# A change to a kernel

A Trainium2 kernel in Tile for eight cores. Each change is traced through the code before it is run; then its result is given, and at the end why.

## The inputs

From the reference program:

~~~python
kernel_name = 'mk_seq_postln_d1_jaxref_r8_15ba76'
_drawn_inputs = setup_float32
def setup_float32(seed: int=0):
    np.random.seed(seed)
    _w = jnp.asarray
    def _L0_attn_setup():
        import jax, jax.numpy as jnp
        import numpy as np
        D_MODEL = 256
        N_HEADS = 16
        SEQ_LEN = 256
        BATCH = 2
        BIAS_MAX = 8.0
        def alibi_bias(n_heads, seq_len, dtype):
            pos = jnp.arange(1 - seq_len, 1, dtype=dtype)
            m = jnp.arange(1, n_heads + 1, dtype=dtype) * (BIAS_MAX / n_heads)
            slopes = 1.0 / 2.0 ** m
            return pos[None, :] * slopes[:, None]
        key = jax.random.key(0)
        k1, k2, k3 = jax.random.split(key, 3)
        s = 1.0 / np.sqrt(D_MODEL)
        x = jax.random.normal(k1, (BATCH, SEQ_LEN, D_MODEL), dtype=jnp.float32)
        Wqkv = jax.random.normal(k2, (3 * D_MODEL, D_MODEL), dtype=jnp.float32) * s
        b_qkv = jnp.zeros((3 * D_MODEL,), dtype=jnp.float32)
        Wout = jax.random.normal(k3, (D_MODEL, D_MODEL), dtype=jnp.float32) * s
        b_out = jnp.zeros((D_MODEL,), dtype=jnp.float32)
        return {'x': x, 'Wqkv': Wqkv, 'b_qkv': b_qkv, 'Wout': Wout, 'b_out': b_out}
    _L0_attn_in = _L0_attn_setup()
    def _L0_ffn_setup():
        import jax, jax.numpy as jnp
        import numpy as np
        TOP_K = 8
        key = jax.random.key(0)
        k0, k1, k2, k3, k4 = jax.random.split(key, 5)
        B, S, H = (1, 128, 256)
        E, I = (64, 96)
        return {'hidden_states': jax.random.normal(k0, (B, S, H), dtype=jnp.float32), 'gate_w': jax.random.normal(k1, (E, H), dtype=jnp.float32) * 0.02, 'w1': jax.random.normal(k2, (E, H, I), dtype=jnp.float32) * 0.02, 'w3': jax.random.normal(k3, (E, H, I), dtype=jnp.float32) * 0.02, 'w2': jax.random.normal(k4, (E, I, H), dtype=jnp.float32) * 0.02}
    _L0_ffn_in = _L0_ffn_setup()
    _d = {'L0_attn_x': _L0_attn_in['x'], 'L0_attn_Wqkv': _L0_attn_in['Wqkv'], 'L0_attn_b_qkv': _L0_attn_in['b_qkv'], 'L0_attn_Wout': _L0_attn_in['Wout'], 'L0_attn_b_out': _L0_attn_in['b_out'], 'L0_ffn_gate_w': _L0_ffn_in['gate_w'], 'L0_ffn_w1': _L0_ffn_in['w1'], 'L0_ffn_w3': _L0_ffn_in['w3'], 'L0_ffn_w2': _L0_ffn_in['w2']}
    _x0 = _d['L0_attn_x']
    _d['L0_attn_x'] = jax.random.normal(jax.random.fold_in(jax.random.key(0), 1), (2, 512, 256), dtype=_x0.dtype)
    del _x0
    return _d
def setup_float32(seed=0):
    import zlib
    import numpy as np
    out = dict(_drawn_inputs(seed))
    spreads = {'L0_attn_b_qkv': (0.0, 0.1), 'L0_attn_b_out': (0.0, 0.1)}
    factors = {'L0_ffn_gate_w': 8.0, 'L0_ffn_w1': 8.0, 'L0_ffn_w3': 8.0, 'L0_ffn_w2': 8.0}
    for name, (base, spread) in spreads.items():
        noise = np.random.default_rng([zlib.crc32(name.encode()), seed]).standard_normal(out[name].shape)
        drawn = base * np.exp(spread * noise) if base else spread * noise
        out[name] = jnp.asarray(drawn.astype(out[name].dtype))
    for name, factor in factors.items():
        out[name] = (out[name] * factor).astype(out[name].dtype)
    return out
def setup_inputs():
    return {k: jnp.asarray(v).astype(jnp.bfloat16) for k, v in setup_float32(0).items()}
~~~

## The kernel

This version passes the check below.

~~~python
from contextlib import ExitStack
import numpy as np
import ml_dtypes
from concourse import mybir
import concourse.bass as bass
AF = mybir.ActivationFunctionType
ALU = mybir.AluOpType
AX = mybir.AxisListType
BF = mybir.dt.bfloat16
F32 = mybir.dt.float32
I32 = mybir.dt.int32
GROUPS = [list(range(8))]
BHEADS = 8
LIM = 67.0
STEP = 8.0
PIECES = [(0, 3), (1, 2)]
BLK = [[(0, 0, 64, 0), (1, 64, 32, 32), (2, 96, 32, 32), (3, 128, 32, 32)], [(0, 0, 64, 0), (1, 64, 64, 0), (2, 128, 32, 32)]]
DIAG = [[0, 128], [64, 128]]
DEN_MIN = float(np.exp(-64.0))
def input_shard_spec():
    r8 = ("core_a", "core_b", "hbm")
    return {
        "L0_attn_x": ("core_a", None, None),
        "L0_ffn_w1": (r8, None, None),
        "L0_ffn_w3": (r8, None, None),
        "L0_ffn_w2": (r8, None, None),
    }
def _consts():
    bf = ml_dtypes.bfloat16
    slopes = 2.0 ** (-0.5 * (np.arange(16) + 1))
    ident = np.eye(128, dtype=np.float32)
    al = np.zeros((128, 512), np.float32)
    k = np.arange(512)
    for rg in range(4):
        for r, row in enumerate([k % 128, k % 128, k - k % 128, k - k % 128, np.ones(512), np.ones(512)]):
            al[32 * rg + r] = row
    vw = np.ones((128, 4, 16), np.float32)
    for h in range(BHEADS, 16):
        for kt in range(4):
            vw[:, kt, h] = np.exp(slopes[h] * (128 * kt + np.arange(128) - 256))
    p = np.arange(128)
    mp = np.stack([0.25 * ((p // 16) % 2 == 0), 0.25 * ((p // 16) % 2 == 1)], axis=1)
    hind = (p[:, None] // 16 == np.arange(8)[None, :]).astype(np.float32)
    thr = np.tile((4 * (LIM + STEP * np.arange(8))) ** 2, (128, 1))
    stp = np.full((128, 8), -STEP)
    stp[:, 7] = -1e30
    first = np.concatenate([ident, mp, hind, thr, stp, vw.reshape(128, 64)], axis=1).astype(bf)
    perj = np.zeros((4, 128, 384), np.float32)
    slow = np.zeros((4, 128, 1024), np.float32)
    for j in range(4):
        ar = np.zeros((128, 4, 128), np.float32)
        pos = np.concatenate([128 * t + 32 * j + np.arange(32) for t in PIECES[0] + PIECES[1]])
        for h in range(16):
            m, rg, pr = h // 8, (h % 8) // 2, h % 2
            s = slopes[h]
            shi = float(np.float32(s).astype(bf))
            slo = float(np.float32(s - shi).astype(bf))
            off = -s * (pos if h < BHEADS else np.full(128, 256))
            ohi = off.astype(np.float32).astype(bf).astype(np.float64)
            olo = off - ohi
            for r, v in enumerate([shi, slo, shi, slo, ohi, olo]):
                ar[32 * rg + r, 2 * m + pr, :] = v
        mask = (p[:, None] <= 32 * j + np.arange(32)[None, :]).astype(np.float32)
        neg = np.tile(-1e30 * (1 - mask.T), (4, 1))
        perj[j] = np.concatenate([ar[:, 0:2].reshape(128, 256), neg], axis=1)
        for pc in range(2):
            pp = pos[64 * pc + p % 64]
            slow[j, :, 512 * pc:512 * pc + 512] = np.where(k[None, :] > pp[:, None], -1e30, k[None, :] - 256.0)
    shi = np.stack([slopes[2 * i + p // 64] for i in range(8)], axis=1)
    slo = shi - shi.astype(np.float32).astype(bf).astype(np.float64)
    slow = np.concatenate([slow, np.tile(np.concatenate([shi, slo, (1 / vw).reshape(128, 64)], axis=1), (4, 1, 1))], axis=2)
    selx = np.zeros((128, 6, 128), np.float32)
    g = np.arange(768)
    for i in range(4):
        for e in range(8):
            selx[32 * i + e] = (g // 96 == e).reshape(6, 128)
    perm = ident.reshape(128, 4, 32)[:, PIECES[0] + PIECES[1], :].reshape(128, 128)
    return first, np.concatenate([al, perm], axis=1).astype(bf), perj.astype(bf), slow.astype(bf), selx.reshape(128, 768).astype(bf)
def kernel(tc, ins, outs):
    nc = tc.nc
    x = ins["L0_attn_x"]
    wqkv = ins["L0_attn_Wqkv"]
    bqkv = ins["L0_attn_b_qkv"]
    wout = ins["L0_attn_Wout"]
    bout = ins["L0_attn_b_out"]
    gw = ins["L0_ffn_gate_w"]
    w1, w3, w2 = ins["L0_ffn_w1"], ins["L0_ffn_w3"], ins["L0_ffn_w2"]
    out = outs[0]
    c_first, c_al, c_perj, c_slow, c_selx = _consts()
    d_first = nc.inline_tensor(c_first, name="c_first")
    d_al = nc.inline_tensor(c_al, name="c_al")
    d_perj = nc.inline_tensor(c_perj, name="c_perj")
    d_slow = nc.inline_tensor(c_slow, name="c_slow")
    d_selx = nc.inline_tensor(c_selx, name="c_selx")
    ET = mybir.EngineType
    with tc.manual_schedule(engines={ET.PE, ET.Activation, ET.DVE, ET.Pool}), tc.sbuf_pool(name="sb", bufs=1) as sb, tc.sbuf_pool(name="wk", bufs=3) as wk, \
            ExitStack() as tc_stack, ExitStack() as phase:
        psm = tc_stack.enter_context(tc.psum_pool(name="psm", bufs=4))
        pst = phase.enter_context(tc.psum_pool(name="pst", bufs=2))
        def big(shape, dt, name):
            return pst.tile(shape, dt, name=name, tag="big")
        def small(shape, dt, name):
            return psm.tile(shape, dt, name=name, tag="small")
        cst = sb.tile([128, 218], BF, name="cst")
        ident = cst[:, 0:128]
        hind = cst[:, 130:138]
        thr, stp = cst[:, 138:146], cst[:, 146:154]
        vw = cst[:, 154:218].rearrange("p (t h) -> p t h", t=4)
        al = sb.tile([128, 640], BF, name="al")
        wq = sb.tile([128, 6, 256], BF, name="wq")
        xs = sb.tile([128, 4, 256], BF, name="xs")
        xq = sb.tile([128, 256], BF, name="xq")
        cj = sb.tile([128, 384], BF, name="cj")
        ar = cj[:, 0:256].rearrange("p (a c) -> p a c", a=2)
        neg = cj[:, 256:384]
        brow = sb.tile([4, 128], BF, name="brow")
        bvrow = sb.tile([2, 128], BF, name="bvrow")
        wo = sb.tile([128, 2, 256], BF, name="wo")
        bo = sb.tile([128, 256], BF, name="bo")
        gws = sb.tile([64, 256], BF, name="gws")
        w1s = sb.tile([128, 2, 768], BF, name="w1s")
        w3s = sb.tile([128, 2, 768], BF, name="w3s")
        w2s = sb.tile([128, 6, 256], BF, name="w2s")
        selx = sb.tile([128, 6, 128], BF, name="selx")
        zw = sb.tile([128, 512], BF, name="zw")
        warm = sb.tile([128, 1], F32, name="warm")
        nc.vector.memset(zw[:], 0.0)
        nc.vector.memset(warm[:], 0.0)
        nc.scalar.dma_start(out=cst[:], in_=d_first[:, :])
        nc.sync.dma_start(out=xs[:], in_=x[0, :, :].rearrange("(a p) f -> p a f", p=128))
        nc.scalar.dma_start(out=wq[:, 0:2, :], in_=wqkv[0:256, :].rearrange("(a p) f -> p a f", p=128))
        pid = nc.sync.partition_id()
        j = nc.sync.snap(pid % 4)
        nc.scalar.dma_start(out=wq[:, 2:4, :], in_=wqkv[256:512, :].rearrange("(a p) f -> p a f", p=128))
        nc.sync.dma_start(out=xq[:], in_=x[0, :, :].rearrange("(t p) f -> t p f", t=4)[:, bass.ds(j * 32, 32), :])
        nc.sync.dma_start(out=brow[:], in_=bqkv[0:512].rearrange("(a p) -> a p", p=128))
        nc.sync.dma_start(out=al[:], in_=d_al[:, :])
        nc.sync.dma_start(out=cj[:], in_=d_perj[bass.ds(j, 1), :, :].rearrange("o p f -> p (o f)"))
        nc.sync.dma_start(out=wq[:, 4:6, :], in_=wqkv[512:768, :].rearrange("(a p) f -> p a f", p=128))
        nc.scalar.activation(warm[:], warm[:], AF.Exp)
        nc.sync.dma_start(out=wo[:], in_=wout[:, :].rearrange("(a p) f -> p a f", p=128))
        for pr in range(2):
            nc.sync.dma_start(out=bvrow[pr:pr + 1, :].rearrange("o (h d) -> o h d", h=8),
                              in_=bqkv[512:768].rearrange("(o h r d) -> r o h d", o=1, r=2, d=16)[pr])
        nc.sync.dma_start(out=bo[:], in_=bout[:].rearrange("(o f) -> o f", o=1).broadcast_to([128, 256]))
        nc.sync.dma_start(out=gws[:], in_=gw[:, :])
        for kt in range(2):
            nc.sync.dma_start(out=w1s[:, kt, :].rearrange("p (e i) -> p e i", e=8),
                              in_=w1[:, kt * 128:kt * 128 + 128, :].rearrange("e p i -> p e i"))
            nc.sync.dma_start(out=w3s[:, kt, :].rearrange("p (e i) -> p e i", e=8),
                              in_=w3[:, kt * 128:kt * 128 + 128, :].rearrange("e p i -> p e i"))
        nc.sync.dma_start(out=selx[:], in_=d_selx[:, :].rearrange("p (a f) -> p a f", a=6))
        slow = sb.tile([128, 1104], BF, name="slow")
        nc.sync.dma_start(out=w2s[:], in_=w2[:, :, :].rearrange("e i h -> (e i) h").rearrange("(a p) h -> p a h", p=128))
        nc.sync.dma_start(out=slow[:], in_=d_slow[bass.ds(j, 1), :, :].rearrange("o p f -> p (o f)"))
        wT = sb.tile([128, 2, 768], BF, name="wT")
        xT = sb.tile([128, 2, 512], BF, name="xT")
        xqT = sb.tile([128, 2, 128], BF, name="xqT")
        woP = sb.tile([128, 2, 256], BF, name="woP")
        woX = sb.tile([128, 2, 2, 128], BF, name="woX")
        gwT = sb.tile([128, 2, 64], BF, name="gwT")
        bias = sb.tile([128, 4], F32, name="bias")
        bv = sb.tile([128, 2], F32, name="bv")
        mpf = sb.tile([128, 2], F32, name="mpf")
        va = sb.tile([128, 4, 16, 17], BF, name="va")
        ones = sb.tile([128, 128], BF, name="ones")
        lnc = sb.tile([128, 2], F32, name="lnc")
        cwx = sb.tile([128, 8, 4, 32], BF, name="cwx")
        nc.gpsimd.memset(ones[:], 1.0)
        nc.gpsimd.memset(lnc[:, 0:1], 1e-5)
        nc.gpsimd.memset(lnc[:, 1:2], -0.5)
        nc.gpsimd.tensor_copy(mpf[:], cst[:, 128:130])
        nc.gpsimd.tensor_copy(va[:, :, :, 16:17], vw.unsqueeze(3))
        nc.gpsimd.memset(cwx[:], 0.0)
        wp = small([128, 512], F32, "wp")
        def spin(k, n=512):
            for i in range(k):
                nc.tensor.matmul(wp[:, 0:n], lhsT=zw[:, 0:128], rhs=zw[:, 0:n], start=True, stop=True)
        spin(6)
        def wsec(sec):
            t = small([128, 2, 256], BF, "wtp")
            for kt in range(2):
                for a in range(2):
                    nc.tensor.transpose(t[:, kt, a * 128:a * 128 + 128], wq[:, 2 * sec + a, kt * 128:kt * 128 + 128], ident)
            return t
        nc.gpsimd.tensor_copy(woX[:].rearrange("p a r (h d) -> p a r h d", h=8), wo[:].rearrange("p a (h r d) -> p a r h d", r=2, d=16))
        qf = sb.tile([128, 2, 128], BF, name="qf")
        qm = sb.tile([128, 2, 2, 128], BF, name="qm")
        qs = sb.tile([128, 2, 128], BF, name="qs")
        ks = sb.tile([128, 2, 512], BF, name="ks")
        kT = sb.tile([128, 2, 512], BF, name="kT")
        nq = sb.tile([128, 1], BF, name="nq")
        nq1 = sb.tile([1, 1], BF, name="nq1")
        rq = sb.tile([128, 8], F32, name="rq")
        nk = sb.tile([128, 1], F32, name="nk")
        nk2 = sb.tile([128, 1], F32, name="nk2")
        viol = sb.tile([128, 8], BF, name="viol")
        okx = sb.tile([128, 8], F32, name="okx")
        shf = sb.tile([128, 1], F32, name="shf")
        tx = [small([128, 512], BF, "xtp") for kt in range(2)]
        for kt in range(2):
            for a in range(4):
                nc.tensor.transpose(tx[kt][:, a * 128:a * 128 + 128], xs[:, a, kt * 128:kt * 128 + 128], ident)
        nc.scalar.activation(xT[:, 0, :], tx[0][:], AF.Copy)
        nc.vector.tensor_copy(xT[:, 1, :], tx[1][:])
        tk = wsec(1)
        nc.vector.tensor_copy(wT[:, :, 256:512], tk[:])
        tq = wsec(0)
        nc.scalar.activation(wT[:, :, 0:256], tq[:], AF.Copy)
        ts2 = small([128, 512], BF, "tsm")
        for kt in range(2):
            nc.tensor.transpose(ts2[:, kt * 128:kt * 128 + 128], xq[:, kt * 128:kt * 128 + 128], ident)
        nc.tensor.transpose(ts2[:, 256:260], brow[:, :], cst[0:4, 0:4])
        ts4 = ts2[:, 0:256].rearrange("p (a t q) -> p a t q", a=2, t=4)
        xq4 = xqT[:].rearrange("p a (t q) -> p a t q", t=4)
        nc.vector.tensor_copy(xq4[:, :, 0:2, :], ts4[:, :, 0::3, :])
        nc.vector.tensor_copy(xq4[:, :, 2:4, :], ts4[:, :, 1:3, :])
        nc.vector.tensor_copy(bias[:], ts2[:, 256:260])
        kp = [big([128, 2, 512], F32, "kp")[:, 0, :] for m in range(2)]
        qp = small([128, 2, 128], F32, "qp")
        def kproj(m):
            for kt in range(2):
                nc.tensor.matmul(kp[m], lhsT=wT[:, kt, 256 + m * 128:256 + m * 128 + 128], rhs=xT[:, kt, :], start=kt == 0, stop=kt == 1)
            nc.scalar.activation(kT[:, m, :], kp[m], AF.Identity, bias=bias[:, 2 + m:3 + m])
        kproj(0)
        for m in range(2):
            for kt in range(2):
                nc.tensor.matmul(qp[:, m, :], lhsT=wT[:, kt, m * 128:m * 128 + 128], rhs=xqT[:, kt, :], start=m + kt == 0, stop=kt == 1,
                                 skip_group_check=True)
        kproj(1)
        nc.vector.tensor_tensor(qf[:], qp[:], bias[:, 0:2].unsqueeze(2).broadcast_to([128, 2, 128]), ALU.add)
        nc.vector.tensor_tensor(qs[:], qf[:], qf[:], ALU.mult)
        for pr in range(2):
            nc.scalar.activation(qm[:, :, pr, :], qf[:], AF.Copy, scale=mpf[:, pr:pr + 1])
        tw = small([128, 2, 384], BF, "wtp")
        for pr in range(2):
            for a in range(2):
                nc.tensor.transpose(tw[:, pr, a * 128:a * 128 + 128], woX[:, a, pr, :], ident)
            nc.tensor.transpose(tw[:, pr, 256:320], gws[:, pr * 128:pr * 128 + 128], cst[0:64, 0:64])
        nc.tensor.transpose(tw[:, 0, 320:322], bvrow[:, :], cst[0:2, 0:2])
        np_ = small([128, 512], F32, "nrm")
        for m in range(2):
            nc.tensor.matmul(np_[:, 8 * m:8 * m + 8], lhsT=qs[:, m, :], rhs=hind, start=True, stop=True)
        nc.vector.tensor_tensor(ks[:, 0, :], kT[:, 0, :], kT[:, 0, :], ALU.mult)
        nc.vector.tensor_reduce(nq[:], np_[:, 0:16], AX.X, ALU.max)
        tv = wsec(2)
        nc.scalar.activation(wT[:, :, 512:768], tv[:], AF.Copy)
        nc.scalar.activation(woP[:], tw[:, :, 0:256], AF.Copy)
        nc.scalar.activation(gwT[:], tw[:, :, 256:320], AF.Copy)
        nc.scalar.activation(bv[:], tw[:, 0, 320:322], AF.Copy)
        nc.tensor.matmul(np_[0:1, 16:144], lhsT=nq[:], rhs=ident, start=True, stop=True)
        nc.vector.tensor_tensor(ks[:, 1, :], kT[:, 1, :], kT[:, 1, :], ALU.mult)
        nc.vector.tensor_reduce(nq1[:], np_[0:1, 16:144], AX.X, ALU.max)
        np2 = small([128, 512], F32, "nrm")
        for m in range(2):
            for t in range(4):
                nc.tensor.matmul(np2[:, 32 * m + 8 * t:32 * m + 8 * t + 8], lhsT=ks[:, m, t * 128:t * 128 + 128], rhs=hind, start=True, stop=True)
        nc.tensor.matmul(np_[:, 144:145], lhsT=ones[0:1, :], rhs=nq1[:], start=True, stop=True)
        nc.vector.tensor_reduce(nk2[:], np2[:, 0:64], AX.X, ALU.max)
        nc.vector.tensor_scalar(nk[:], np_[:, 144:145], nk2[:], None, ALU.mult)
        nc.vector.tensor_scalar(viol[:], thr, nk[:], None, ALU.is_lt)
        def vproj(t2):
            vp = small([128, 2, 256], F32, "vp")
            for tt in range(2):
                t = 2 * t2 + tt
                for kt in range(2):
                    nc.tensor.matmul(vp[:, tt, :], lhsT=xT[:, kt, t * 128:t * 128 + 128], rhs=wT[:, kt, 512:768], start=tt + kt == 0, stop=kt == 1,
                                     skip_group_check=True)
            nc.vector.tensor_tensor(va[:, 2 * t2:2 * t2 + 2, :, 0:16], vp[:].rearrange("p t (h d) -> p t h d", h=16),
                                    vw[:, 2 * t2:2 * t2 + 2, :].unsqueeze(3).broadcast_to([128, 2, 16, 16]), ALU.mult)
        pT = [sb.tile([128, 16, 160], BF, name=f"pT{i}") for i in range(2)]
        def scores(pc, st, a, h):
            m, rg, pr = h // 8, (h % 8) // 2, h % 2
            rows, rows6 = slice(32 * rg, 32 * rg + 32), slice(32 * rg, 32 * rg + 6)
            first = h % 2 == 0
            for kt, c0, n, q0 in BLK[pc]:
                q = slice(64 * pc + q0, 64 * pc + q0 + n)
                nc.tensor.matmul(st[:, a, c0:c0 + n], lhsT=kT[rows, m, kt * 128:kt * 128 + 128], rhs=qm[rows, m, pr, q],
                                 start=first, stop=False, skip_group_check=True)
                first = False
                if h < BHEADS:
                    nc.tensor.matmul(st[:, a, c0:c0 + n], lhsT=al[rows6, kt * 128:kt * 128 + 128], rhs=ar[rows6, pr, q],
                                     start=False, stop=False, skip_group_check=True)
            for c0 in DIAG[pc]:
                nc.tensor.matmul(st[:, a, c0:c0 + 32], lhsT=neg[rows, :], rhs=cst[rows, rows], start=False, stop=True, skip_group_check=True)
        def score_mm(i):
            pc, i4 = i // 4, i % 4
            st = big([128, 2, 512], F32, "st")
            for hh in range(2):
                for b in range(2):
                    scores(pc, st[:, :, 160 * hh:160 * hh + 160], b, 4 * i4 + 2 * b + hh)
            return st
        def score_exp(i, st):
            pc, i4 = i // 4, i % 4
            nc.scalar.activation(pT[pc][:, 4 * i4:4 * i4 + 4, :].rearrange("p (b h) c -> p b (h c)", b=2), st[:, :, 0:320], AF.Exp, bias=shf[:])
        def score_step(i):
            score_exp(i, score_mm(i))
        def pv_step(cp, pc, i4):
            blks = [(kt, c0 + d, q0 + d) for kt, c0, n, q0 in BLK[pc] for d in range(0, n, 32)]
            for h0 in range(4 * i4, 4 * i4 + 4, 2):
                for kt, c0, q0 in blks:
                    for h in (h0, h0 + 1):
                        p0 = 64 * (h % 2) + q0
                        nc.tensor.matmul(cp[p0:p0 + 32, h // 2, 0:17], lhsT=pT[pc][:, h, c0:c0 + 32], rhs=va[:, kt, h, :],
                                         start=h < 2 and kt == 0, stop=True, skip_group_check=True)
        x1f = [sb.tile([64, 256], F32, name=f"x1f{i}") for i in range(2)]
        def t_ctx(pc, cp):
            ctx = wk.tile([128, 128], BF, name="ctx")
            den = wk.tile([128, 8], F32, name="den")
            rec = wk.tile([128, 8], F32, name="rec")
            nc.vector.tensor_scalar(den[:], cp[:, :, 16], 1e-30, None, ALU.max)
            nc.vector.reciprocal(rec[:], den[:])
            nc.vector.tensor_tensor(ctx[:].rearrange("p (h d) -> p h d", h=8), cp[:, :, 0:16],
                                    rec[:].unsqueeze(2).broadcast_to([128, 8, 16]), ALU.mult)
            return ctx, den
        def t_res(pc):
            yp = small([128, 256], F32, "yp")
            yp = yp[64 * pc:64 * pc + 64, :]
            idp = al[:, 512 + 64 * pc:576 + 64 * pc]
            nc.tensor.matmul(yp, lhsT=idp, rhs=xq[:], start=True, stop=False)
            nc.tensor.matmul(yp, lhsT=idp, rhs=bo[:], start=False, stop=False)
            return yp
        def t_ctxT(ctx):
            ctxT = wk.tile([128, 2, 64], BF, name="ctxT")
            tc2 = small([128, 128], BF, "tc2")
            nc.tensor.transpose(tc2[:], ctx[:], ident)
            nc.vector.tensor_tensor(ctxT[:], tc2[:].rearrange("p (r q) -> p r q", r=2), bv[:].unsqueeze(2).broadcast_to([128, 2, 64]), ALU.add)
            return ctxT
        def t_out(yp, ctxT):
            for pr in range(2):
                nc.tensor.matmul(yp, lhsT=ctxT[:, pr, :], rhs=woP[:, pr, :], start=False, stop=pr == 1)
        def t_stats(src, rows):
            s6 = wk.tile([128, 6], F32, name="s6")[rows, :]
            mv = wk.tile([128, 2], F32, name="mv")[rows, :]
            rs = wk.tile([128, 2], F32, name="rs")[rows, :]
            nc.vector.bn_stats(s6, src)
            nc.vector.bn_aggr(mv, s6)
            nc.gpsimd.tensor_tensor(rs[:, 1:2], mv[:, 1:2], lnc[rows, 0:1], ALU.add)
            nc.gpsimd.tensor_tensor(rs[:, 0:1], rs[:, 1:2], lnc[rows, 1:2], ALU.pow)
            return mv, rs
        def t_norm(dst, src, st):
            nc.vector.tensor_scalar(dst, src, st[0][:, 0:1], st[1][:, 0:1], ALU.subtract, ALU.mult)
        def t_x1T(pc):
            tx1 = small([128, 2, 64], BF, "tx1")
            r = ROWS[pc]
            for m in range(2):
                nc.tensor.transpose(tx1[:, m, :], x1[r, m * 128:m * 128 + 128], cst[r, r])
            if pc:
                nc.scalar.activation(x1T[:, pc, :, :], tx1[:], AF.Copy)
            else:
                nc.vector.tensor_copy(x1T[:, pc, :, :], tx1[:])
        def t_x1f(pc, yp, st):
            r = ROWS[pc]
            nm = wk.tile([128, 1], F32, name="nm")
            nc.vector.scalar_tensor_tensor(nm[r, :], st[0][:, 0:1], -1.0, st[1][:, 0:1], ALU.mult, ALU.mult)
            nc.scalar.activation(x1f[r, :], yp, AF.Identity, bias=nm[r, :], scale=st[1][:, 0:1])
        def t_x1l(pc):
            r = ROWS[pc]
            nc.gpsimd.tensor_tensor(x1l[r, :], x1f[r, :], x1[r, :], ALU.subtract)
        x1l = sb.tile([128, 256], BF, name="x1l")
        x1lT = sb.tile([128, 2, 128], BF, name="x1lT")
        def r_lo():
            tx2 = small([128, 2, 128], BF, "tx1")
            for m in range(2):
                nc.tensor.transpose(tx2[:, m, :], x1l[:, m * 128:m * 128 + 128], ident)
            nc.scalar.activation(x1lT[:], tx2[:], AF.Copy)
        def r_logits():
            lp = small([128, 64], F32, "lp")
            for pc in range(2):
                for m in range(2):
                    nc.tensor.matmul(lp[ROWS[pc], :], lhsT=x1T[:, pc, m, :], rhs=gwT[:, m, :], start=m == 0, stop=False, skip_group_check=True)
            for m in range(2):
                nc.tensor.matmul(lp[:], lhsT=x1lT[:, m, :], rhs=gwT[:, m, :], start=False, stop=m == 1, skip_group_check=True)
            return lp
        m8 = sb.tile([128, 8], F32, name="m8")
        lr = sb.tile([128, 64], F32, name="lr")
        ee = sb.tile([128, 64], F32, name="ee")
        e2 = sb.tile([128, 64], F32, name="e2")
        zz = sb.tile([128, 4], F32, name="zz")
        cwf = sb.tile([128, 64], F32, name="cwf")
        def r_top1(lp):
            nc.vector.max(m8[:], lp[:])
            nc.vector.tensor_scalar(zz[:, 0:1], m8[:, 0:1], -0.5, None, ALU.mult)
            nc.scalar.activation(ee[:], lp[:], AF.Tanh, bias=zz[:, 0:1], scale=0.5)
            nc.vector.match_replace(lr[:], m8[:], lp[:], -3.0e38)
        def r_top2():
            nc.vector.tensor_scalar(e2[:], ee[:], -1.0, 1.0, ALU.mult, ALU.add)
            nc.vector.reciprocal(e2[:], e2[:])
            nc.vector.scalar_tensor_tensor(ee[:], ee[:], 1.0, e2[:], ALU.add, ALU.mult, accum_out=zz[:, 1:2])
            nc.vector.scalar_tensor_tensor(cwf[:], lr[:], -2.0e38, ee[:], ALU.is_le, ALU.mult, accum_out=zz[:, 2:3])
            nc.vector.scalar_tensor_tensor(zz[:, 3:4], zz[:, 1:2], 1e-20, zz[:, 2:3], ALU.mult, ALU.add)
            nc.vector.reciprocal(zz[:, 3:4], zz[:, 3:4])
            nc.vector.tensor_scalar(cwx[:, :, :, 0:8], cwf[:].rearrange("p (s e) -> p s e", s=8).unsqueeze(2).broadcast_to([128, 8, 4, 8]),
                                    zz[:, 3:4], None, ALU.mult)
        def r_cw():
            for half in range(2):
                tcw = small([128, 4, 128], BF, "tcw")
                for s in range(4):
                    nc.tensor.transpose(tcw[:, s, :], cwx[:, 4 * half + s, :, :].rearrange("p r e -> p (r e)"), ident)
                if half:
                    nc.scalar.activation(cwS[:, 4:8, :], tcw[:], AF.Copy)
                else:
                    nc.vector.tensor_copy(cwS[:, 0:4, :], tcw[:])
        ROWS = [slice(0, 64), slice(64, 128)]
        xT_all = [sb.tile([128, 8, 2, 64], BF, name=f"xTa{i}") for i in range(2)]
        cwR = sb.tile([128, 8, 2, 64], BF, name="cwR")
        cwS = sb.tile([128, 8, 128], BF, name="cwS")
        yR = [[sb.tile([128, 8, 64], BF, name=f"yR{i}{k}") for k in range(2)] for i in range(2)]
        yS = [[sb.tile([128, 8, 64], BF, name=f"yS{i}{k}") for k in range(2)] for i in range(2)]
        oR = [sb.tile([64, 8, 256], BF, name=f"oR{i}") for i in range(2)]
        x1T = sb.tile([128, 2, 2, 64], BF, name="x1T")
        x1 = sb.tile([128, 256], BF, name="x1")
        x1f = sb.tile([128, 256], F32, name="x1f")
        shared = [t[:] for l in (xT_all, [cwR], yR[0], yR[1], oR) for t in l]
        vio2 = [sb.tile([128, 8], BF, name=f"vio2{i}") for i in range(2)]
        flag = [sb.tile([128, 1], I32, name=f"flag{i}") for i in range(2)]
        slp = sb.tile([128, 8], F32, name="slp")
        mx = sb.tile([128, 8], F32, name="mx")
        cpx = sb.tile([128, 8, 32], F32, name="cpx")
        def check_den(pc, den):
            nc.vector.tensor_scalar(vio2[pc][:], den[:], DEN_MIN, None, ALU.is_lt)
            fp = small([128, 8], F32, "fp")
            nc.tensor.matmul(fp[:], lhsT=ones[:], rhs=vio2[pc][:], start=True, stop=True)
            return fp
        def set_flag(pc, fp):
            nc.vector.tensor_reduce(flag[pc][:], fp[:], AX.X, ALU.max)
        def exact_rows(pc):
            cols = slice(64 * pc, 64 * pc + 64)
            px = small([128, 8, 34], F32, "px")
            winv = slow[:, 1040:1104].rearrange("p (t h) -> p t h", t=4)
            nc.vector.tensor_tensor(slp[:], slow[:, 1024:1032], slow[:, 1032:1040], ALU.add)
            for i in range(8):
                m, rg = i // 4, i % 4
                rows = slice(32 * rg, 32 * rg + 32)
                sp = small([128, 512], F32, "sp")
                ss = wk.tile([128, 512], F32, name="ss")
                pb = wk.tile([128, 512], BF, name="pb")
                pt = wk.tile([128, 4, 2, 64], BF, name="pt")
                for pr in range(2):
                    nc.tensor.matmul(sp[64 * pr:64 * pr + 64, :], lhsT=qm[rows, m, pr, cols], rhs=kT[rows, m, :], start=True, stop=True)
                nc.vector.scalar_tensor_tensor(ss[:], slow[:, 512 * pc:512 * pc + 512], slp[:, i:i + 1], sp[:], ALU.mult, ALU.add)
                nc.vector.tensor_reduce(mx[:, i:i + 1], ss[:], AX.X, ALU.max)
                nc.vector.tensor_scalar(mx[:, i:i + 1], mx[:, i:i + 1], -1.0, None, ALU.mult)
                nc.scalar.activation(pb[:], ss[:], AF.Exp, bias=mx[:, i:i + 1])
                tp = small([128, 4, 128], BF, "tp")
                for kt in range(4):
                    nc.tensor.transpose(tp[:, kt, :], pb[:, 128 * kt:128 * kt + 128], ident)
                nc.vector.tensor_tensor(pt[:], tp[:].rearrange("p t (h q) -> p t h q", h=2),
                                        winv[:, :, 2 * i:2 * i + 2].unsqueeze(3).broadcast_to([128, 4, 2, 64]), ALU.mult)
                for kt in range(4):
                    nc.tensor.matmul(px[:, i, :], lhsT=pt[:, kt, :, :].rearrange("p h q -> p (h q)"),
                                     rhs=va[:, kt, 2 * i:2 * i + 2, :].rearrange("p h d -> p (h d)"), start=i + kt == 0, stop=kt == 3,
                                     skip_group_check=True)
            for pr in range(2):
                nc.vector.tensor_copy(cpx[64 * pr:64 * pr + 64, :, 0:17], px[64 * pr:64 * pr + 64, :, 17 * pr:17 * pr + 17])
            ctx, den = t_ctx(pc, cpx)
            yp = t_res(pc)
            t_out(yp, t_ctxT(ctx))
            st = t_stats(yp, ROWS[pc])
            t_norm(x1[ROWS[pc], :], yp, st)
            t_x1T(pc)
            t_x1f(pc, yp, st)
            nc.scalar.activation(warm[:], warm[:], AF.Silu)
        def load_flag(pc):
            return nc.values_load(flag[pc][0:1, 0:1], min_val=0, max_val=128)
        def recheck(pc, bad):
            with tc.If(bad > 0):
                exact_rows(pc)
        st_0 = score_mm(0)
        nc.tensor.matmul(np2[:, 64:72], lhsT=ones[:], rhs=viol[:], start=True, stop=True)
        nc.vector.scalar_tensor_tensor(okx[:], np2[:, 64:72], 0.5, stp, ALU.is_gt, ALU.mult, accum_out=shf[:])
        score_exp(0, st_0)
        vproj(0)
        score_step(1)
        vproj(1)
        score_step(2)
        score_step(3)
        cp = {0: small([128, 8, 32], F32, "cp")}
        for i in range(3):
            pv_step(cp[0], 0, i)
        score_step(4)
        pv_step(cp[0], 0, 3)
        yp0 = t_res(0)
        ctx0, den0 = t_ctx(0, cp[0])
        score_step(5)
        ctxT0 = t_ctxT(ctx0)
        score_step(6)
        t_out(yp0, ctxT0)
        fp0 = check_den(0, den0)
        st0 = t_stats(yp0, ROWS[0])
        set_flag(0, fp0)
        score_step(7)
        bad0 = load_flag(0)
        nc.scalar.activation(warm[:], warm[:], AF.Silu)
        cp[1] = big([128, 2, 512], F32, "cp")[:, 0, 0:256].rearrange("p (h d) -> p h d", h=8)
        for i in range(2):
            pv_step(cp[1], 1, i)
        t_norm(x1[ROWS[0], :], yp0, st0)
        t_x1T(0)
        pv_step(cp[1], 1, 2)
        t_x1f(0, yp0, st0)
        recheck(0, bad0)
        with tc.collective(replica_groups=GROUPS, shared_outs=shared, sems=9) as cc:
            def xcast(pc):
                cc.remote_dma_broadcast_einops(xT_all[pc][:].rearrange("p r a f -> p r (a f)"), x1T[:, pc, :, :].rearrange("p a f -> p (a f)"),
                                               remote_sem=cc.sems[pc], repeat="R p f -> S p R f")
            xcast(0)
            t_x1l(0)
            pv_step(cp[1], 1, 3)
            phase.close()
            ctx1, den1 = t_ctx(1, cp[1])
            yp1 = t_res(1)
            ctxT1 = t_ctxT(ctx1)
            t_out(yp1, ctxT1)
            fp1 = check_den(1, den1)
            st1 = t_stats(yp1, ROWS[1])
            set_flag(1, fp1)
            bad1 = load_flag(1)
            asb = [sb.tile([128, 6, 512], BF, name=f"asb{i}") for i in range(2)]
            cwB = [sb.tile([128, 6, 512], BF, name=f"cwB{i}") for i in range(2)]
            gs = [sb.tile([128, 6, 512], BF, name=f"gs{i}") for i in range(2)]
            pgu = tc_stack.enter_context(tc.psum_pool(name="pgu", bufs=4))
            gup = {}
            def gu_mm(pc, mt):
                p = [pgu.tile([128, 512], F32, name="gu", tag="gu") for wi in range(2)]
                for wi, wsb in enumerate((w1s, w3s)):
                    for kt in range(2):
                        nc.tensor.matmul(p[wi][:], lhsT=wsb[:, kt, mt * 128:mt * 128 + 128], rhs=xT_all[pc][:, :, kt, :],
                                         start=kt == 0, stop=kt == 1)
                gup[pc, mt] = p[1]
                nc.scalar.activation(gs[pc][:, mt, :], p[0][:], AF.Silu)
            def gu_mul(pc, mt):
                nc.vector.tensor_tensor(gs[pc][:, mt, :], gs[pc][:, mt, :], gup[pc, mt][:], ALU.mult)
            def gu(pc, mt):
                gu_mm(pc, mt)
                gu_mul(pc, mt)
            def cwbc(pc, mts, direct):
                for mt in mts:
                    p = small([128, 512], F32, "cwp")
                    rows = slice(32 * (mt % 4), 32 * (mt % 4) + 32)
                    nc.tensor.matmul(p[:], lhsT=selx[rows, mt, :], rhs=cwR[rows, :, pc, :], start=True, stop=True)
                    if direct:
                        nc.vector.tensor_tensor(asb[pc][:, mt, :], gs[pc][:, mt, :], p[:], ALU.mult)
                    else:
                        nc.scalar.activation(cwB[pc][:, mt, :], p[:], AF.Copy)
                        nc.vector.tensor_tensor(asb[pc][:, mt, :], gs[pc][:, mt, :], cwB[pc][:, mt, :], ALU.mult)
            def yout(pc, ht):
                p = small([128, 512], F32, "yps")
                for mt in range(6):
                    nc.tensor.matmul(p[:], lhsT=w2s[:, mt, ht * 128:ht * 128 + 128], rhs=asb[pc][:, mt, :], start=mt == 0, stop=mt == 5)
                pv = p[:].rearrange("p (r f) -> p r f", r=8)
                nc.scalar.activation(yS[pc][ht][:], pv, AF.Copy)
                cc.remote_dma_broadcast_einops(yR[pc][ht][:], yS[pc][ht][:], remote_sem=cc.sems[3 + 2 * pc + ht], rearrange="R p S f -> S p R f")
            def final(pc):
                zp = small([64, 256], F32, "zp")
                nc.tensor.matmul(zp[:], lhsT=cst[ROWS[pc], ROWS[pc]], rhs=x1[ROWS[pc], :], start=True, stop=True)
                for ht in range(2):
                    cc.wait_inc(cc.sems[3 + 2 * pc + ht], 16, acquire=[yR[pc][ht][:]])
                    for r in range(8):
                        nc.tensor.matmul(zp[:, 128 * ht:128 * ht + 128], lhsT=yR[pc][ht][:, r, :], rhs=ident,
                                         start=False, stop=True, skip_group_check=True)
                ob = wk.tile([64, 256], BF, name="ob")
                st = t_stats(zp[:], slice(0, 64))
                t_norm(ob[:], zp[:], st)
                cc.remote_dma_broadcast_einops(oR[pc][:], ob[:], remote_sem=cc.sems[7 + pc], repeat="R p f -> S p R f")
            def store(pc):
                cc.wait_inc(cc.sems[7 + pc], 16, acquire=[oR[pc][:]])
                for i in range(2):
                    t = PIECES[pc][i]
                    for b in range(2):
                        eng = nc.sync if b == 0 else nc.scalar
                        eng.dma_start(out=out[b, 128 * t:128 * t + 128, :].rearrange("(j q) d -> q j d", j=4),
                                      in_=oR[pc][32 * i:32 * i + 32, 4 * b:4 * b + 4, :])
            cc.wait_inc(cc.sems[0], 16, acquire=[xT_all[0][:]])
            gu_mm(0, 0)
            t_norm(x1[ROWS[1], :], yp1, st1)
            t_x1f(1, yp1, st1)
            gu_mul(0, 0)
            gu(0, 1)
            t_x1T(1)
            recheck(1, bad1)
            xcast(1)
            t_x1l(1)
            gu(0, 2)
            r_lo()
            gu_mm(0, 3)
            lp = r_logits()
            r_top1(lp)
            gu_mul(0, 3)
            gu_mm(0, 4)
            r_top2()
            gu_mul(0, 4)
            gu(0, 5)
            r_cw()
            cc.remote_dma_broadcast_einops(cwR[:].rearrange("p r a f -> p r (a f)"), cwS[:], remote_sem=cc.sems[2], rearrange="R p S f -> S p R f")
            cc.wait_inc(cc.sems[1], 16, acquire=[xT_all[1][:]])
            gu(1, 0)
            gu(1, 1)
            gu(1, 2)
            cc.wait_inc(cc.sems[2], 16, acquire=[cwR[:]])
            cwbc(0, (0, 1, 2, 3), False)
            gu(1, 3)
            cwbc(0, (4, 5), True)
            cwbc(1, (0, 1), False)
            gu(1, 4)
            yout(0, 0)
            cwbc(1, (2, 3), False)
            gu(1, 5)
            yout(0, 1)
            cwbc(1, (4, 5), True)
            yout(1, 0)
            yout(1, 1)
            final(0)
            store(0)
            final(1)
            store(1)
~~~

## The check

Each version is built for the chip and then run in the instruction-level simulator with its race detector on. The run must end, and the outputs must be finite and agree with the reference within bounds. A version can fail by a data race, a semaphore race, a deadlock, NaN or inf, wrong values, a read of memory that it has not written, or a refusal by the build. The simulator fills memory that was never written with NaN and refuses most reads of bytes that still belong to an earlier tile. Tile gives a tile its slot at its first write; tiles of one tag take their slots in the order in which the code first writes them, while other ready work may be reordered; a deadlock over slots is found when the kernel is built.

## Change 1, to the kernel above

~~~diff
--- before.py
+++ after.py
@@ -232,12 +232,10 @@
         nc.vector.tensor_tensor(qs[:], qf[:], qf[:], ALU.mult)
         for pr in range(2):
             nc.scalar.activation(qm[:, :, pr, :], qf[:], AF.Copy, scale=mpf[:, pr:pr + 1])
-        tw = small([128, 2, 384], BF, "wtp")
+        tw = small([128, 2, 256], BF, "wtp")
         for pr in range(2):
             for a in range(2):
                 nc.tensor.transpose(tw[:, pr, a * 128:a * 128 + 128], woX[:, a, pr, :], ident)
-            nc.tensor.transpose(tw[:, pr, 256:320], gws[:, pr * 128:pr * 128 + 128], cst[0:64, 0:64])
-        nc.tensor.transpose(tw[:, 0, 320:322], bvrow[:, :], cst[0:2, 0:2])
         np_ = small([128, 512], F32, "nrm")
         for m in range(2):
             nc.tensor.matmul(np_[:, 8 * m:8 * m + 8], lhsT=qs[:, m, :], rhs=hind, start=True, stop=True)
@@ -245,9 +243,7 @@
         nc.vector.tensor_reduce(nq[:], np_[:, 0:16], AX.X, ALU.max)
         tv = wsec(2)
         nc.scalar.activation(wT[:, :, 512:768], tv[:], AF.Copy)
-        nc.scalar.activation(woP[:], tw[:, :, 0:256], AF.Copy)
-        nc.scalar.activation(gwT[:], tw[:, :, 256:320], AF.Copy)
-        nc.scalar.activation(bv[:], tw[:, 0, 320:322], AF.Copy)
+        nc.scalar.activation(woP[:], tw[:], AF.Copy)
         nc.tensor.matmul(np_[0:1, 16:144], lhsT=nq[:], rhs=ident, start=True, stop=True)
         nc.vector.tensor_tensor(ks[:, 1, :], kT[:, 1, :], kT[:, 1, :], ALU.mult)
         nc.vector.tensor_reduce(nq1[:], np_[0:1, 16:144], AX.X, ALU.max)
@@ -335,8 +331,7 @@
             rs = wk.tile([128, 2], F32, name="rs")[rows, :]
             nc.vector.bn_stats(s6, src)
             nc.vector.bn_aggr(mv, s6)
-            nc.gpsimd.tensor_tensor(rs[:, 1:2], mv[:, 1:2], lnc[rows, 0:1], ALU.add)
-            nc.gpsimd.tensor_tensor(rs[:, 0:1], rs[:, 1:2], lnc[rows, 1:2], ALU.pow)
+            nc.gpsimd.tensor_scalar(rs[:, 0:1], mv[:, 1:2], 1e-5, -0.5, ALU.add, ALU.pow)
             return mv, rs
         def t_norm(dst, src, st):
             nc.vector.tensor_scalar(dst, src, st[0][:, 0:1], st[1][:, 0:1], ALU.subtract, ALU.mult)
@@ -460,6 +455,8 @@
             t_norm(x1[ROWS[pc], :], yp, st)
             t_x1T(pc)
             t_x1f(pc, yp, st)
+            if pc:
+                t_x1l(pc)
             nc.scalar.activation(warm[:], warm[:], AF.Silu)
         def load_flag(pc):
             return nc.values_load(flag[pc][0:1, 0:1], min_val=0, max_val=128)
@@ -474,6 +471,12 @@
         score_step(1)
         vproj(1)
         score_step(2)
+        tw2 = small([128, 3, 64], BF, "wtp")
+        for a in range(2):
+            nc.tensor.transpose(tw2[:, a, :], gws[:, a * 128:a * 128 + 128], cst[0:64, 0:64])
+        nc.tensor.transpose(tw2[:, 2, 0:2], bvrow[:, :], cst[0:2, 0:2])
+        nc.vector.tensor_copy(gwT[:], tw2[:, 0:2, :])
+        nc.vector.tensor_copy(bv[:], tw2[:, 2, 0:2])
         score_step(3)
         cp = {0: small([128, 8, 32], F32, "cp")}
         for i in range(3):
@@ -515,7 +518,6 @@
             fp1 = check_den(1, den1)
             st1 = t_stats(yp1, ROWS[1])
             set_flag(1, fp1)
-            bad1 = load_flag(1)
             asb = [sb.tile([128, 6, 512], BF, name=f"asb{i}") for i in range(2)]
             cwB = [sb.tile([128, 6, 512], BF, name=f"cwB{i}") for i in range(2)]
             gs = [sb.tile([128, 6, 512], BF, name=f"gs{i}") for i in range(2)]
@@ -534,16 +536,16 @@
             def gu(pc, mt):
                 gu_mm(pc, mt)
                 gu_mul(pc, mt)
-            def cwbc(pc, mts, direct):
+            def cwbc(pc, mts):
                 for mt in mts:
                     p = small([128, 512], F32, "cwp")
                     rows = slice(32 * (mt % 4), 32 * (mt % 4) + 32)
                     nc.tensor.matmul(p[:], lhsT=selx[rows, mt, :], rhs=cwR[rows, :, pc, :], start=True, stop=True)
-                    if direct:
-                        nc.vector.tensor_tensor(asb[pc][:, mt, :], gs[pc][:, mt, :], p[:], ALU.mult)
-                    else:
-                        nc.scalar.activation(cwB[pc][:, mt, :], p[:], AF.Copy)
-                        nc.vector.tensor_tensor(asb[pc][:, mt, :], gs[pc][:, mt, :], cwB[pc][:, mt, :], ALU.mult)
+                    nc.scalar.activation(cwB[pc][:, mt, :], p[:], AF.Copy)
+            def acw(pc, mts):
+                for mt in mts:
+                    eng = nc.gpsimd if mt in (1, 3) else nc.vector
+                    eng.tensor_tensor(asb[pc][:, mt, :], gs[pc][:, mt, :], cwB[pc][:, mt, :], ALU.mult)
             def yout(pc, ht):
                 p = small([128, 512], F32, "yps")
                 for mt in range(6):
@@ -551,7 +553,7 @@
                 pv = p[:].rearrange("p (r f) -> p r f", r=8)
                 nc.scalar.activation(yS[pc][ht][:], pv, AF.Copy)
                 cc.remote_dma_broadcast_einops(yR[pc][ht][:], yS[pc][ht][:], remote_sem=cc.sems[3 + 2 * pc + ht], rearrange="R p S f -> S p R f")
-            def final(pc):
+            def zsum(pc):
                 zp = small([64, 256], F32, "zp")
                 nc.tensor.matmul(zp[:], lhsT=cst[ROWS[pc], ROWS[pc]], rhs=x1[ROWS[pc], :], start=True, stop=True)
                 for ht in range(2):
@@ -559,58 +561,69 @@
                     for r in range(8):
                         nc.tensor.matmul(zp[:, 128 * ht:128 * ht + 128], lhsT=yR[pc][ht][:, r, :], rhs=ident,
                                          start=False, stop=True, skip_group_check=True)
+                return zp, t_stats(zp[:], slice(0, 64))
+            def zout(pc, zp, st):
                 ob = wk.tile([64, 256], BF, name="ob")
-                st = t_stats(zp[:], slice(0, 64))
                 t_norm(ob[:], zp[:], st)
                 cc.remote_dma_broadcast_einops(oR[pc][:], ob[:], remote_sem=cc.sems[7 + pc], repeat="R p f -> S p R f")
             def store(pc):
                 cc.wait_inc(cc.sems[7 + pc], 16, acquire=[oR[pc][:]])
                 for i in range(2):
                     t = PIECES[pc][i]
-                    for b in range(2):
-                        eng = nc.sync if b == 0 else nc.scalar
-                        eng.dma_start(out=out[b, 128 * t:128 * t + 128, :].rearrange("(j q) d -> q j d", j=4),
-                                      in_=oR[pc][32 * i:32 * i + 32, 4 * b:4 * b + 4, :])
+                    eng = nc.sync if i == 0 else nc.scalar
+                    eng.dma_start(out=out[:, 128 * t:128 * t + 128, :].rearrange("b (j q) d -> q b j d", j=4),
+                                  in_=oR[pc][32 * i:32 * i + 32, :, :].rearrange("q (b j) d -> q b j d", b=2))
             cc.wait_inc(cc.sems[0], 16, acquire=[xT_all[0][:]])
             gu_mm(0, 0)
             t_norm(x1[ROWS[1], :], yp1, st1)
             t_x1f(1, yp1, st1)
+            t_x1T(1)
+            t_x1l(1)
             gu_mul(0, 0)
-            gu(0, 1)
-            t_x1T(1)
-            recheck(1, bad1)
+            recheck(1, load_flag(1))
             xcast(1)
-            t_x1l(1)
-            gu(0, 2)
+            gu_mm(0, 1)
             r_lo()
-            gu_mm(0, 3)
+            gu_mul(0, 1)
+            gu_mm(0, 2)
             lp = r_logits()
             r_top1(lp)
+            gu_mul(0, 2)
+            gu_mm(0, 3)
+            r_top2()
+            gu_mm(0, 4)
             gu_mul(0, 3)
-            gu_mm(0, 4)
-            r_top2()
+            r_cw()
+            cc.remote_dma_broadcast_einops(cwR[:].rearrange("p r a f -> p r (a f)"), cwS[:], remote_sem=cc.sems[2], rearrange="R p S f -> S p R f")
             gu_mul(0, 4)
             gu(0, 5)
-            r_cw()
-            cc.remote_dma_broadcast_einops(cwR[:].rearrange("p r a f -> p r (a f)"), cwS[:], remote_sem=cc.sems[2], rearrange="R p S f -> S p R f")
             cc.wait_inc(cc.sems[1], 16, acquire=[xT_all[1][:]])
             gu(1, 0)
             gu(1, 1)
+            cc.wait_inc(cc.sems[2], 16, acquire=[cwR[:]])
+            cwbc(0, (0, 1))
             gu(1, 2)
-            cc.wait_inc(cc.sems[2], 16, acquire=[cwR[:]])
-            cwbc(0, (0, 1, 2, 3), False)
+            acw(0, (0, 1))
+            cwbc(0, (2, 3))
             gu(1, 3)
-            cwbc(0, (4, 5), True)
-            cwbc(1, (0, 1), False)
+            acw(0, (2, 3))
+            cwbc(0, (4, 5))
             gu(1, 4)
+            acw(0, (4, 5))
+            cwbc(1, (0, 1))
+            gu(1, 5)
+            acw(1, (0, 1))
             yout(0, 0)
-            cwbc(1, (2, 3), False)
-            gu(1, 5)
+            cwbc(1, (2, 3))
+            acw(1, (2, 3))
+            cwbc(1, (4, 5))
+            acw(1, (4, 5))
             yout(0, 1)
-            cwbc(1, (4, 5), True)
             yout(1, 0)
             yout(1, 1)
-            final(0)
+            zp0, sz0 = zsum(0)
+            zp1, sz1 = zsum(1)
+            zout(0, zp0, sz0)
             store(0)
-            final(1)
+            zout(1, zp1, sz1)
             store(1)
~~~

### Trace

1. Diff in order:
 - `tw` shrinks to `[128, 2, 256]` BF and loses the `gws` and `bvrow` transposes. `woP` now reads all of `tw`. The `gwT` and `bv` copies leave this place.
 - `t_stats` computes the power with one `nc.gpsimd.tensor_scalar`.
 - `exact_rows` gains `t_x1l(pc)` when `pc` is 1.
 - `tw2`, a new tile of tag `small`, is written after `score_step(2)`, and two DVE copies fill `gwT` and `bv`.
 - `load_flag(1)` moves to the `recheck(1, …)` call.
 - `cwbc` splits into a PE and ACT part and `acw` (Pool for mt 1 and 3, otherwise DVE).
 - `final` splits into `zsum` and `zout`. `store` issues one DMA per piece.
 - The order inside the collective changes.

2. Are `tw` and `woP` consistent? Four transposes write `tw[:, pr, 0:128]` and `tw[:, pr, 128:256]` for pr 0 and 1, which is every element. `nc.scalar.activation(woP[:], tw[:], AF.Copy)` has `[128, 2, 256]` on both sides. The tile takes 1024 bytes of a 2 KiB bank.

3. Is `tw2` written where it is read? For a = 0 and 1, `gws[:, a*128:…]` is `[64, 128]`, so its transpose is `[128, 64]` and fills `tw2[:, a, :]`. `bvrow` is `[2, 128]`, giving `tw2[:, 2, 0:2]`. The copies read only `tw2[:, 0:2, :]` and `tw2[:, 2, 0:2]`; elements 130 to 191 stay unread. A bf16 transpose writes aligned pairs by the Trainium skill's PSUM page: the starts are elements 0, 64 and 128, the counts even, the step one, so no element lands elsewhere.

4. Do `gwT` and `bv` exist before their first readers? `bv` is first read in `t_ctxT(ctx0)`, after `score_step(5)`; its copy comes before `score_step(3)`. `gwT` is read in `r_logits`, far later. `exact_rows(0)` is also later. `gws` and `bvrow` come from sync DMAs at the top, so the transposes depend on those loads and on nothing downstream.

5. Can `tw2` jam the four `small` slots? Its predecessors are `np2`, `vp` 0 and `vp` 1, whose last readers (`okx`, the two `va` multiplies) precede it on DVE. The tiles before them finish in `nk` and `nq1`, also earlier. After it come `cp[0]`, `yp0`, `tc2`, `fp0`: the tile reusing the slot of `tw2` needs two DVE copies that precede `t_ctx(0, …)`. No instruction waits on a later one of its own queue.

6. The new statistic: `rs[:, 0:1] = (mv[:, 1:2] + 1e-5) ** -0.5`. Both tensors are SBUF F32 on the same rows, so Pool touches no PSUM. `pow` already ran on Pool here, as `tensor_tensor`; the immediates are ordinary fp32. `rs[:, 1:2]` is now unwritten: who reads it? `t_norm`, `t_x1f` and `nm` use only `st[1][:, 0:1]`. The `lnc` writes become dead. The Trainium skill does not say which ALU ops Pool's `tensor_scalar` accepts, so a small doubt about legality remains.

7. `x1l` for rows 64 to 127: `t_x1l(1)` now precedes the recheck. Would a taken branch leave it stale? `if pc: t_x1l(pc)` inside `exact_rows` recomputes it after the new `x1` and `x1f`. For pc 0, `t_x1l(0)` stands after `recheck(0, bad0)`. `r_lo` follows both.

8. `x1T` for pc 1 is written before `recheck(1, …)` and again in it; `xcast(1)` follows. The in-flight `xcast(0)` reads `x1T[:, 0]`, and these writes touch `x1T[:, 1]`. `load_flag(1)` is evaluated as an argument, before the `If` opens, and `set_flag(1, fp1)` is earlier. `yp1` has its last ordinary read in `t_x1f(1, …)`, so at most `px`, `sp`, `tp` and later `yp` plus small temporaries are live in the branch.

9. `pgu`, four slots. (0,0) takes slots 0 and 1, (0,1) 2 and 3, (0,2) 0 and 1, after `gu_mul(0, 0)`. (0,3) takes 2 and 3 after `gu_mul(0, 1)`. (0,4) needs two slots: two are free at the latest with `gu_mul(0, 2)`, which stands before `gu_mm(0, 3)`. `gu(0, 5)` needs two as well, free at the latest with `gu_mul(0, 3)`, also earlier. From (1,0) on, each product precedes the next pair. The slots close without a cycle.

10. `acw`: are all `asb` slices written before `yout`? For pc 0: mts (0,1), (2,3), (4,5), all before `yout(0, 0)`. For pc 1 the last is `acw(1, (4, 5))`, before `yout(1, 0)`. `gs[1]` slices 4 and 5 come from `gu(1, 4)` and `gu(1, 5)`, before that. `cwB` is written by `cwbc` for the same mts each time, and `cwR` is acquired on `sems[2]` before the first. Pool takes `gs`, `cwB`, `asb`, all SBUF; Tile supplies the semaphores between Pool, DVE, ACT and PE. pc 0, mt 4 and 5 now round the broadcast weight to bf16 first, as the other four already did, and that weight was already bf16 in `cwS`, so selection by ones reproduces it.

11. `zsum(0)` and `zsum(1)` hold two `small` slots; after the `yps` tiles nothing else wants them. Two live `mv` and `rs` fit `bufs=3`. The bank of `zp` is cleared by the `x1` matmul over `[64, 256]`, and the 16 matmuls that follow add. A cross-core cycle? `zsum(1)` waits on `sems[5]` and `sems[6]`, fed by `yout(1, …)`, which every core issues before `zsum(0)`. `store(0)` waits on `sems[7]`, fed by `zout(0)`, issued before it on every core. Values stay 16 per semaphore, one wait each.

12. `store`: `out[:, 128t:…]` becomes q 32, b 2, j 4, d 256; `oR[32i:32i+32]` splits into b and j with r = 4b + j, matching the old `4 * b:4 * b + 4`. Partition is dim 0 and d is contiguous. The two pieces cover disjoint rows t. Four dimensions match the skill's 4-D layout for engine operands; a DMA limit is not stated.

13. Weighing: no slot cycle, unwritten read or missing order appeared. The riskiest new access is Pool's `acw` beside DVE on `asb`, closed by every `acw` standing before its `yout` and by tracked tiles. Leftover doubts are the Pool `pow` form and the four-dimensional store at build. The forecast is a pass.

Verdict before the run: it passes the check (chance of passing: 82 in 100).

### Result

The version was refused by the build.

~~~text
AssertionError: tensor_scalar on nc.gpsimd: op0=add and op1=pow must each be one of bypass, add, subtract, mult, max, min, is_equal, is_gt, is_ge, is_le, is_lt, the Pool engine's TENSOR_SCALAR op set (neuron-cc: NCC_IXCG966 "Instruction engine check failed (Pool)"; a bit-vector op pair is a Vector-engine-only form there, NCC_IBIR766). not_equal and the bit-vector ops run on nc.vector.tensor_scalar; divide, pow, mod and abs_max on neither engine's tensor_scalar
~~~

## Trying a fix

Step 6 left this as a doubt about Pool's `tensor_scalar`. The message fits one line: in `t_stats`, `nc.gpsimd.tensor_scalar(rs[:, 0:1], mv[:, 1:2], 1e-5, -0.5, ALU.add, ALU.pow)` has op0=add, which is listed, and op1=pow, refused on either engine's form. The two `tensor_tensor` lines must return; `lnc` is still filled.

~~~diff
--- before.py
+++ after.py
@@ -332,5 +332,6 @@
             nc.vector.bn_stats(s6, src)
             nc.vector.bn_aggr(mv, s6)
-            nc.gpsimd.tensor_scalar(rs[:, 0:1], mv[:, 1:2], 1e-5, -0.5, ALU.add, ALU.pow)
+            nc.gpsimd.tensor_tensor(rs[:, 1:2], mv[:, 1:2], lnc[rows, 0:1], ALU.add)
+            nc.gpsimd.tensor_tensor(rs[:, 0:1], rs[:, 1:2], lnc[rows, 1:2], ALU.pow)
             return mv, rs
         def t_norm(dst, src, st):
~~~

The restored pair is the one that the passing kernel built with, and its operands `lnc` are still written by the two `memset` lines, so the refusal goes. It adds no tile or slot. The build stopped early, so later parts of the change have not been tried: the four-dimensional store, the Pool multiplies in `acw`, and the slots of `tw2` and `zp1`. Those carry the remaining risk; a pass is likelier than not. Chance of passing: 77 in 100.

The patched version was refused by the build.

~~~text
ValueError: Unable to balance aps with more than 3 dims for APs out and oR0_297 with shapes [32, 2, 4, 256] and [32, 8, 1, 256]; aps [[256, 32], [131072, 2], [8192, 4], [1, 256]] and [[2048, 32], [256, 8], [1, 1], [1, 256]]
Generated at kernel.py:575
ant_traceback:   File "test.py", line 546, in test_kernel
_ret = kernel(tc, ins, outs)
File "kernel.py", line 628, in kernel
store(0)
File "kernel.py", line 575, in store
eng.dma_start(out=out[:, 128 * t:128 * t + 128, :].rearrange("b (j q) d -> q b j d", j=4),
I-1523: ACT DMACopy wait:S[DMAHW5_88]>=32 wait:S[DMAHOSTGEN0_88]>=48 wait:S[collective_7_88]>=16 out=[sym_ap(out)] in=[sym_ap(oR0_297)] queue=qActDynamicHW mode=Copy oob_is_err=True cce_op=AluOpType.bypass single_packet=False ant_dge_precooked=False  update:S[DMAHW5_88]+=16 layer=timed_kernel
~~~

### A second try, on top of the first

The first fault is gone; the build now gets as far as the `store(0)` call and meets a second one, which step 12 left as a doubt. The message wants at most 3 dims. For `out` it prints steps 256, 131072, 8192 and 1: q, b, j and d. Batch b steps 512 * 256 = 131072, while four steps of j make 4 * 8192 = 32768, so b and j cannot merge. The `oR0` side does merge them, into 8 steps of 256, and is padded to four dims. The ACT queue marks the piece with `i` 1; the other piece and both pieces of `store(1)` have the same shape. The change set it off by putting both batches in one DMA. A repair has to issue one DMA per batch, three dims on each side; the split over queues by piece can stay.

~~~diff
--- before.py
+++ after.py
@@ -573,6 +573,7 @@
                     t = PIECES[pc][i]
                     eng = nc.sync if i == 0 else nc.scalar
-                    eng.dma_start(out=out[:, 128 * t:128 * t + 128, :].rearrange("b (j q) d -> q b j d", j=4),
-                                  in_=oR[pc][32 * i:32 * i + 32, :, :].rearrange("q (b j) d -> q b j d", b=2))
+                    for b in range(2):
+                        eng.dma_start(out=out[b, 128 * t:128 * t + 128, :].rearrange("(j q) d -> q j d", j=4),
+                                      in_=oR[pc][32 * i:32 * i + 32, 4 * b:4 * b + 4, :])
             cc.wait_inc(cc.sems[0], 16, acquire=[xT_all[0][:]])
             gu_mm(0, 0)
~~~

Each DMA is now q 32, j 4, d 256 on both sides, the form that the passing kernel built with, and the slices `4 * b:4 * b + 4` cover all eight ranks. Four DMAs per call instead of two write disjoint rows, so no race is added. What remains is whatever the build had not reached, and the simulation: the Pool multiplies and the values. The trace's steps on these look sound. Chance of passing: 84 in 100.

The patched version passed the check.

The run confirms that both refusals are gone and that the rest of change 1 passes; the patched version was not run on a chip. Both patches cure their fault. They give up the fused statistic and the single DMA per piece; the queue split by piece stays. "must return" says too much, since the `ALU.add` alone is legal in Pool's `tensor_scalar`. So does "has to issue one DMA per batch": one per `j` also leaves three dims. "gets as far as the `store(0)` call" is not shown either: the message gives the line that generated the DMA, and the refused instruction already carries its semaphore waits, so the code after that call may have been traced by then.

## Why change 1 failed

Two rules decide the case, each from its message. An ALU op is accepted per instruction and engine, and Pool's `tensor_scalar` lacks `pow`. The two sides of a DMA, after merging what can be merged and matching their shapes, may keep at most three dims.

Before the change, `pow` stood in a `tensor_tensor` with its exponent in `lnc`, and `store` indexed the batch away, `out[b, …]`, so that each DMA had only q, j and d. Both refusals concern an instruction's form, and the first hid the second.

On a chip. The build refuses this version, so no program exists and nothing reaches a chip.

The trace in hindsight. Step 6 went wrong. It looked at the right instruction and reasoned that "`pow` already ran on Pool here, as `tensor_tensor`; the immediates are ordinary fp32". That carried an ALU op from one instruction to another without support. The removed code gave a hint: it held the constants 1e-5 and -0.5 in `lnc`, filled by two memsets, and spent two instructions where one with immediates would have been shorter, had it been legal.

Step 12 checked that the elements match, and they do, but took comfort from a layout for engine operands, which says nothing about a DMA. It did not test whether b and j merge in `out`; the removed loop over `b` was the hint there. Step 13 kept both points as leftover doubts beside a forecast of a pass, and both came true.

Step 10 undercounts: besides pc 0, the `direct` path had served `cwbc(1, (4, 5), True)`, so those two slices also pass through `cwB` now. The bf16 argument covers them too. Step 5 is inexact where it says that the tiles before `np2` finish in `nk` and `nq1`: that holds for `np_`, while `tw` and `tv` finish in the ACT copies to `woP` and `wT`. Those copies also stand earlier, so the conclusion is not affected.

To carry over. When a change moves an ALU op to another instruction or engine, as in fusing a Pool `tensor_tensor` pair into one `tensor_scalar` with immediates, check each ALU op against the op set of the new instruction on its engine. A `pow` accepted in Pool's `tensor_tensor` does not show that `tensor_scalar` takes it. When a change joins DMAs, work out the steps of both sides and count the dims that are left after merging, not only whether the elements match.
